# A change to a kernel

A Trainium2 kernel in raw Bass. Each change is traced through the code before it is run; then its result is given, and at the end why.

## The inputs

From the reference program:

~~~python
kernel_name = 'mk_conv_seq_d4_conv_nhwc96_r2_2deded'
~~~

The reference program's inputs, by name, type and shape:

~~~text
x: float32 [8, 64, 64, 48]
L0_conv_w_qkv: float32 [48, 144]
L0_conv_b_qkv: float32 [144]
L0_conv_w_ln: float32 [48, 48]
L0_conv_b_ln: float32 [48]
L0_conv_bn_gamma: float32 [48]
L0_conv_bn_beta: float32 [48]
L0_conv_bn_mean: float32 [48]
L0_conv_bn_var: float32 [48]
L0_conv_w1: float32 [1, 1, 96, 96]
L0_conv_b1: float32 [96]
L0_conv_w2: float32 [3, 3, 96, 96]
L0_conv_b2: float32 [96]
L0_conv_w3: float32 [1, 1, 96, 48]
L0_conv_b3: float32 [48]
L1_conv_dw_kernel: float32 [3, 3, 1, 48]
L1_conv_dw_bias: float32 [48]
L1_conv_pw_kernel: float32 [1, 1, 48, 48]
L1_conv_pw_bias: float32 [48]
L1_conv_gamma: float32 [48]
L1_conv_beta: float32 [48]
L1_conv_moving_mean: float32 [48]
L1_conv_moving_var: float32 [48]
L2_conv_Wr: float32 [48, 4]
L2_conv_br: float32 [4]
L2_conv_Wpw: float32 [4, 48, 192]
L2_conv_bpw: float32 [4, 192]
L2_conv_Wdw: float32 [4, 3, 3, 192]
L2_conv_bdw: float32 [4, 192]
L2_conv_Wpwl: float32 [4, 192, 48]
L2_conv_bpwl: float32 [4, 48]
L2_conv_g1: float32 [192]
L2_conv_b1: float32 [192]
L2_conv_m1: float32 [192]
L2_conv_v1: float32 [192]
L2_conv_g2: float32 [192]
L2_conv_b2: float32 [192]
L2_conv_m2: float32 [192]
L2_conv_v2: float32 [192]
L2_conv_g3: float32 [48]
L2_conv_b3: float32 [48]
L2_conv_m3: float32 [48]
L2_conv_v3: float32 [48]
L3_conv_dw_kernel: float32 [3, 3, 1, 48]
L3_conv_dw_bias: float32 [48]
L3_conv_pw_kernel: float32 [1, 1, 48, 48]
L3_conv_pw_bias: float32 [48]
L3_conv_gamma: float32 [48]
L3_conv_beta: float32 [48]
L3_conv_moving_mean: float32 [48]
L3_conv_moving_var: float32 [48]
~~~

## The kernel

This version passes the check below. Parts that the changes do not touch are left out, as marked.

~~~python
from contextlib import ExitStack
import concourse.bass as bass
from concourse import mybir
F32 = mybir.dt.float32
F32R = mybir.dt.float32r
ALU = mybir.AluOpType
ACT = mybir.ActivationFunctionType
AX = mybir.AxisListType
IMAGES, H, W, C = 8, 64, 64, 48
C2 = 2 * C
TOKENS = H * W
PAIRS = H // 2
HALF = TOKENS // 2
STEP = 2
RUN = PAIRS // STEP
EXPERTS = 4
M = 192
M1 = 128
M2 = M - M1
TAPS = 9
WP = W + 2
BANK = 512
CHUNKS = TOKENS // BANK
PCHUNKS = HALF // BANK
ROWS = BANK // W
Q_AT, X_AT, ONE_AT, K_AT, TOK = 0, C, 2 * C, 2 * C + 1, 3 * C + 1
ODD_AT = 64
P2 = ODD_AT + C
# ... lines 29 to 39 left out
U_ROWS = U_WDW + EXPERTS * TAPS
Y_DW, Y_DWB, Y_B1, Y_B3 = 0, 2 * TAPS, 2 * TAPS + 2, 2 * TAPS + 4
Y_ALL = Y_B3 + 1
E_BOTTOM, E_OTHER, E_ALL = M1, M1 + M2, M1 + 3 * M2
SPARE = ODD_AT - C
# ... lines 45 to 48 left out
X_LOADS, STORES = 3 * STEP, 2 * STEP
Y1_BUFFERS = 3
PIECES = 4
# ... lines 52 to 58 left out
        sem, each, nth = self.readers[k - 2]
# ... lines 60 to 66 left out
        self.sem, self.each = sem, each
    def begin(self, engine, image):
        self.engine, self.image, self.k = engine, image, 0
# ... lines 70 to 75 left out
def columns(ap, offset, dims):
    return bass.AP(ap.tensor, ap.offset + offset, [list(ap.ap[0])] + [list(d) for d in dims])
# ... lines 78 to 80 left out
def conv_chain_kernel(nc, a, out):
    ctx = ExitStack()
    with ctx:
        def sb(name, shape, dt=F32):
            return ctx.enter_context(nc.sbuf_tensor(name, shape, dt))
        def sem(name):
            return ctx.enter_context(nc.semaphore(name))
# ... lines 88 to 104 left out
        w2_h, w2_l = sb("w2_h", [128, TAPS, C2], F32R), sb("w2_l", [C2, TAPS, C2], F32R)
# ... lines 106 to 114 left out
        s1, s2, u, r = (sb(n, [128, k, 2 * RUN]) for n, k in (("s1", 2), ("s2", 1), ("u", 2), ("r", 1)))
# ... lines 116 to 120 left out
        dyn = sb("dyn", [128, Y_ALL])
        routed = sb("routed", [P2, M])
        wk, mean_b = routed[0:C2, :], routed[:, 0:128]
        ew_h, ew_l = (sb(n, [C2, E_ALL], F32R) for n in ("ew_h", "ew_l"))
        mixed = sb("mixed", [128, 2 * C])
        pk = mixed[:, :].rearrange("p (c f) -> p c f", c=2)
        prod = mixed[:, 0:Y_ALL * EXPERTS].rearrange("p (y e) -> p y e", e=EXPERTS)
        pc = sb("pc", [128, 3, C])
# ... lines 129 to 136 stand in the diff
        v = sb("v", [P2, 2, BANK])
        a_parts = {n: sb(f"a_parts{n}", [128, 2, PAIRS + 2, WP], F32R) for n in (L1, L3)}
        a_h, a_l = ({n: a_parts[n][0:P2, part, :, :] for n in (L1, L3)} for part in range(2))
        b_parts = y1_parts[:, :, 1:PAIRS + 1, :]
        x2 = [sb(f"x2_{name}", [C2, HALF], F32R) for name in ("even", "odd")]
        x2_h, x2_l = (y1_parts[0:P2, part, PAIRS + 1:H + 1, 1:W + 1] for part in range(2))
        h1a = sb("h1a", [128, H + 2, WP])
        h1b = sb("h1b", [128, PAIRS + 2, WP])
        dwa = sb("dwa", [128, H, W])
        dwb = sb("dwb", [128, PAIRS, W])
# ... lines 147 to 152 left out
        def scratch(partitions, width):
            at = scratch_used[0]
            scratch_used[0] += width
            assert scratch_used[0] <= (H + 2) * WP
            return h1a_flat[0:partitions, at:at + width]
# ... lines 158 to 167 left out
        w2_f, wt_f = scratch(128, TAPS * C2), scratch(P2, 6 * C2)
        w2_two_f, w2_one_f = scratch(128, 3 * C2), scratch(128, 3 * C2)
        col96, colm = scratch(P2, T_ROWS), scratch(128, 2 * U_ROWS).rearrange("p (c u) -> p c u", c=2)
        banks = [ctx.enter_context(nc.psum_tensor(f"bank{n}", [128, BANK], F32)) for n in range(8)]
# ... lines 172 to 185 left out
        xq_ready, y1_slope, y1_max, y1h_ready, y1l_ready, y1l_last = (
            sem(n) for n in ("xq_ready", "y1_slope", "y1_max", "y1h_ready", "y1l_ready", "y1l_last"))
# ... lines 188 to 191 left out
        tap1_ready, edge_cleared = sem("tap1_ready"), sem("edge_cleared")
        last_third_copied, thirds_copied = sem("last_third_copied"), [sem(f"thirds_copied{p}") for p in range(PIECES)]
        diag_ready, taps_done = sem("diag_ready"), sem("taps_done")
        h1b_ready, h1a_ready, h2_ready = (sem(n) for n in ("h1b_ready", "h1a_ready", "h2_ready"))
        v3_ready, ah3_ready, al3_ready = (sem(n) for n in ("v3_ready", "ah3_ready", "al3_ready"))
        sync_waits = sem("sync_waits")
        outc_ready, ot_ready, stored = sem("outc_ready"), sem("ot_ready"), sem("stored")
        attn_chain, attn2_chain = Chain(sem("attn_chain"), 5), Chain(sem("attn2_chain"), 2)
# ... lines 200 to 206 stand in the diff
                      + [(gt_ready, 2, 2), (w1_ready, 1, 1)]
                      + [(xq_ready, CHUNKS, n + 1) for n in range(CHUNKS)])
        B_W3, B_L1, B_RW, B_HALO, B_E = 0, (4, 5, 6, 7), 8, 9, 10
        ring_b = Ring(banks[2:4], [(v_ready, PCHUNKS, n + 1) for n in range(PCHUNKS)]
                      + [(x2_ready, PCHUNKS, n + 1) for n in range(PCHUNKS)]
                      + [(rwz_ready, 1, 1), (h1b_ready, 6, 2)]
                      + [(h1b_ready, 6, n + 3) for n in range(4)] + [(h1a_ready, 8, n + 1) for n in range(8)])
        C_1, C_2 = 0, 8
        ring_c = Ring(banks[4:6], [(y1_max, CHUNKS, n + 1) for n in range(CHUNKS)]
                      + [(y2_ready, CHUNKS, n + 1) for n in range(CHUNKS)])
        D_P, D_L3, D_OUT = 0, (4, 5, 7, 9), (6, 8, 10, 11)
        ring_d = Ring(banks[6:8], [(ah3_ready, PCHUNKS, n + 1) for n in range(PCHUNKS)]
                      + [(outc_ready, PCHUNKS, 1), (outc_ready, PCHUNKS, 2), (ot_ready, 4, 1), (outc_ready, PCHUNKS, 3),
                         (ot_ready, 4, 2), (outc_ready, PCHUNKS, 4), (ot_ready, 4, 3), (ot_ready, 4, 4)], first_free=True)
# ... lines 221 to 230 stand in the diff
                r0 = n * UNIT_ROWS
                return h1b, dwb[:, r0:r0 + UNIT_ROWS, :], 1, r0
            r0 = (n - OTHER_UNITS) * UNIT_ROWS
            return h1a, dwa[:, r0:r0 + UNIT_ROWS, :], 0, r0
# ... lines 235 to 250 stand in the diff
        tap_diag = tok[:, :, :, :].rearrange("p b i c -> p (b i c)")[:, 0:TAPS * 128]
        loads, first_loads = [], []
        def load(dst, src):
            loads.append((dst, src))
        def both(table, r0, rows, src):
            return columns(table[r0:r0 + rows, :], 0, [[ODD_AT, 2], [1, C]]), twice(src)
# ... lines 257 to 285 left out
        for par in range(2):
            half, apart = slice(par * C, (par + 1) * C), slice(par * ODD_AT, par * ODD_AT + C)
            for n, name in ((L1, "L1_conv_pw_kernel"), (L3, "L3_conv_pw_kernel")):
                load(columns(pw[n][apart, :], 0, [[ODD_AT, 2], [1, C]]), twice(a[name].rearrange("a b i o -> (a b i) o")))
            wpw_src = a["L2_conv_Wpw"].rearrange("e c m -> c e m")
            load(wpw[half, :, :], wpw_src)
# ... lines 292 to 301 left out
        for r0, rows, src in ((U_BPW, EXPERTS, a["L2_conv_bpw"]), (U_BDW, EXPERTS, a["L2_conv_bdw"]),
                              (U_WDW, EXPERTS * TAPS, a["L2_conv_Wdw"].rearrange("e h w m -> (e h w) m"))):
            load(tab192[r0:r0 + rows, :], src)
        cleared_tiles = [w1b, w2_one_f, tab96, w3p, pw[L1], pw[L3], wr]
        def y1_tokens(k):
            return y1[:, k % Y1_BUFFERS, :].rearrange("p (j w) -> p j w", w=W)
        def y1_view(tile, k):
            r0 = 1 + 2 * ROWS * (k // 2) + k % 2
            return tile[:, r0:r0 + 2 * ROWS - 1:2, 1:W + 1]
        def tokens(at, outer=()):
            return columns(tok[:, :, :, :], at, [*outer, [TOK, 2 * RUN], [1, C]])
        def token(par, i, at, n):
            return tok[:, par, i, at:at + n]
        def after(engine, semaphore, value):
            if not isinstance(value, int) or value > 0:
                engine.wait_ge(semaphore, value)
        marks = {}
        H1B_WRITES, H1A_WRITES = 6, 8
        POOL_CHUNKS = CHUNKS - 1
# ... lines 321 to 325 left out
        def _(dve):
# ... lines 327 to 346 left out
            def fold_norm(inv, shift, gamma, mean, beta):
                step(nc.vector.reciprocal(inv, inv))
                step(nc.vector.tensor_tensor(inv, inv, gamma, ALU.mult))
                step(nc.vector.tensor_tensor(shift, inv, mean, ALU.mult))
# ... lines 351 to 358 left out
            for at in (0, ODD_AT):
                step(nc.vector.tensor_scalar(bn_fold[:, at:at + C], ident[0:C + 1, 0:C], inv0[:, 0:1], None, ALU.mult))
            step(nc.vector.tensor_copy(bn_fold[:, P2:P2 + 1], ident[0:C + 1, C:C + 1]))
            step(nc.vector.tensor_copy(bn_fold[0:C, P2:P2 + 1], shift96[0:C, L0:L0 + 1]), "bn_fold")
            for at in (0, ODD_AT):
                step(nc.vector.tensor_copy(twin[at:at + C, :], ident[at:at + C, at:at + C]))
# ... lines 365 to 367 left out
            step(nc.vector.tensor_reduce(qk_mean[:, :], qk, axis=AX.X, op=ALU.add))
            step(nc.vector.tensor_scalar(qk_mean[:, :], qk_mean[:, :], -1.0 / C, None, ALU.mult))
            step(nc.vector.tensor_tensor(wqk[:, :].rearrange("p (s c) -> p s c", s=2), qk,
                                         columns(qk_mean[:, :], 0, [[1, 2], [0, C]]), ALU.add))
            for par in range(2):
                step(nc.vector.tensor_scalar(qkw[:, par * C2:(par + 1) * C2], wqk[:, :], mask_token[:, par:par + 1], None, ALU.mult))
# ... lines 374 to 377 left out
            step(nc.vector.tensor_tensor(p1b[:, C2:C2 + 1], banks[4][0:C, C:C + 1], col0[0:C, Z_BLN:Z_BLN + 1], ALU.add), "p1")
# ... lines 379 to 381 left out
            step(nc.vector.tensor_scalar(b2s[:, :], b2c[:, :], SLOPE, None, ALU.mult), "attention")
            def prepare_conv2():
                dve.wait_ge(w2_loaded, 16 * W2_LOADS)
                w2_src = w2_f.rearrange("p (t o) -> p t o", t=TAPS)
# ... lines 386 to 389 left out
                for tile, rows in ((y1_parts, H + 2), (a_parts[L1], PAIRS + 2), (a_parts[L3], PAIRS + 2)):
                    edge = tile[:, :, :, :].bitcast(F32)
                    step(nc.vector.memset(edge[:, :, 0:rows:rows - 1, :], 0.0))
# ... lines 393 to 399 left out
            def prepare_norms():
                dve.wait_ge(prep_pe, 10)
                step(nc.vector.tensor_copy(col96[:, :], banks[7][0:P2, 0:T_ROWS]))
                step(nc.vector.tensor_copy(colm[:, :, :], banks[6][:, 0:2 * 64].rearrange("p (c u) -> p c u", c=2)[:, :, 0:U_ROWS]), "columns")
                step(nc.vector.tensor_scalar_add(inv96[:, L1:], col96[:, T_VAR:T_VAR + 3], BN_EPS))
                step(nc.vector.tensor_scalar_add(invm[:, :, :], colm[:, :, U_VAR:U_VAR + 2], BN_EPS), "variances")
            def prepare_pairs():
# ... lines 407 to 409 left out
                step(nc.vector.tensor_scalar(norm1[:, 0:M1], ident[:, :], invm[:, 0, 0:1], None, ALU.mult))
                step(nc.vector.tensor_scalar(norm1[0:M2, M1:M], ident[0:M2, 0:M2], invm[0:M2, 1, 0:1], None, ALU.mult))
                step(nc.vector.tensor_scalar(norm3[:, :], ident[0:C, 0:C], inv96[0:C, L2:L2 + 1], None, ALU.mult))
                dve.wait_ge(prep_pe, 12)
                for n, (layer, s0, pwb) in enumerate(((L1, T_S1, T_PWB1), (L3, T_S3, T_PWB3))):
                    step(nc.vector.scalar_tensor_tensor(out=conv_bias[:, n:n + 1], in0=banks[7][0:P2, 64 + n:65 + n],
                                                        scalar=col96[:, pwb:pwb + 1], in1=inv96[:, layer:layer + 1],
                                                        op0=ALU.add, op1=ALU.mult))
                    step(nc.vector.tensor_tensor(conv_bias[:, n:n + 1], conv_bias[:, n:n + 1], shift96[:, layer:layer + 1], ALU.add))
                    step(nc.vector.tensor_tensor(wt_f.rearrange("p (k g o) -> p k g o", k=3, g=4),
                                                 columns(col96[:, :], s0, [[1, 3], [3, 4], [0, C]]),
                                                 columns(pw[layer][:, :], 0, [[0, 3], [0, 4], [1, C]]), ALU.mult))
                    own, beside = (wt_f.rearrange("p (k b g o) -> p k b g o", k=3, b=2, g=2)[:, :, b, :, :] for b in range(2))
                    for src, parts in ((own, [t[layer][0:P2, :, :] for t in (wt_h, wt_l)]),
                                       (beside, [t[:, :, :].bitcast(F32R) for t in wt_beside[layer]])):
                        hi, lo = (columns(t, 0, [[P2, 3], [ODD_AT, 2], [1, C]]) for t in parts)
# ... lines 426 to 428 left out
            def prepare_experts():
# ... lines 430 to 433 left out
                step(nc.vector.tensor_tensor(pick[:, ODD_AT:P2], ident[0:C2, 0:C], ident[0:C2, C:C2], ALU.add))
                dve.wait_ge(prep_pe, 15)
                step(nc.vector.tensor_tensor(wpw[:, :, :], wpw[:, :, :], columns(banks[7][0:C2, :], 192, [[0, EXPERTS], [1, M]]), ALU.mult))
                step(nc.vector.tensor_tensor(wpl[:, :, :, :].rearrange("p e c f -> p (e c) f"),
                                             wpl[:, :, :, :].rearrange("p e c f -> p (e c) f"),
                                             columns(banks[7][:, :], 128, [[0, 2 * EXPERTS], [1, C]]), ALU.mult))
                step(nc.vector.memset(mask_half[:, :], 0.0))
                for half in range(2):
                    step(nc.vector.memset(mask_half[half * M2:(half + 1) * M2, half:half + 1], 1.0))
                for c in range(2):
                    w_in = colm[:, c, U_WDW:U_ROWS].rearrange("p (e t) -> p t e", e=EXPERTS)
                    step(nc.vector.tensor_scalar(lin[:, Y_DW + c * TAPS:Y_DW + (c + 1) * TAPS, :], w_in,
                                                 invm[:, c, 1:2], None, ALU.mult))
                    step(nc.vector.tensor_scalar(lin[:, Y_DWB + c, :], colm[:, c, U_BDW:U_BDW + EXPERTS], invm[:, c, 1:2], None, ALU.mult))
                    step(nc.vector.tensor_scalar(lin[:, Y_B1 + c, :], colm[:, c, U_BPW:U_BPW + EXPERTS], invm[:, c, 0:1], None, ALU.mult))
                    step(nc.vector.tensor_copy(lin_const[:, Y_DWB + c:Y_DWB + c + 1], shiftm[:, c, 1:2]))
                    step(nc.vector.tensor_copy(lin_const[:, Y_B1 + c:Y_B1 + c + 1], shiftm[:, c, 0:1]))
                step(nc.vector.tensor_scalar(lin[0:P2, Y_B3, :], col96[:, T_BPWL:T_BPWL + EXPERTS], inv96[:, L2:L2 + 1], None, ALU.mult))
# ... lines 452 to 454 left out
            def norms_begin(image):
                attn_chain.begin(dve, image)
                dve.wait_ge(squared, 16 * image + 16)
                attn_chain(nc.vector.tensor_reduce(s1[:, :, :], tokens(Q_AT, [[K_AT - Q_AT, 2]]), axis=AX.X, op=ALU.add))
                attn_chain(nc.vector.tensor_scalar_add(s1[:, :, :], s1[:, :, :], 1e-7))
                nc.vector.reciprocal(u[:, :, :], s1[:, :, :]).then_inc(u_ready, 1)
                dve.wait_ge(q4_ready, image + 1)
                dve.wait_ge(u_ready, image + 1)
                attn_chain(nc.vector.tensor_reduce(s2[:, 0, :], q4.rearrange("p (n c) -> p n c", c=C), axis=AX.X, op=ALU.add))
                attn_chain(nc.vector.tensor_tensor(s2[:, 0, :], s2[:, 0, :], u[:, 0, :], ALU.mult))
                attn_chain(nc.vector.tensor_tensor(s2[:, 0, :], s2[:, 0, :], u[:, 0, :], ALU.mult))
                nc.vector.tensor_scalar_max(s2[:, 0, :], s2[:, 0, :], 1e-12).then_inc(norm_q, 1)
                attn_chain.end()
            def norms_end(image):
# ... lines 469 to 471 left out
                attn2_chain(nc.vector.tensor_tensor(r[:, 0, :], r[:, 0, :], u[:, 0, :], ALU.mult))
                q = tokens(Q_AT)
                nc.vector.tensor_tensor(q, q, columns(r[:, :, :], 0, [[1, 2 * RUN], [0, C]]), ALU.mult).then_inc(q_scaled, 1)
                attn2_chain.end()
            def sums_out(image):
                bank = ring_a.bank(A_G)
                dve.wait_ge(g_done, 2 * image + 2)
                for at in (0, ODD_AT):
                    nc.vector.tensor_copy(gs[at:at + C, :], bank[at:at + C, 0:SUMS]).then_inc(gs_ready, 1)
# ... lines 481 to 483 left out
                nc.vector.tensor_tensor(gm[:, :], both_parities, gram_mask[:, :], ALU.mult).then_inc(gt_ready, 1)
            def conv1_weights(image):
# ... lines 486 to 488 left out
                dve.wait_ge(root_k, image + 1)
                nc.vector.reciprocal(rk[:, :], rk[:, :]).then_inc(rk_ready, 1)
                dve.wait_ge(rk_ready, image + 1)
                nc.vector.tensor_scalar(w1_cur[0:C, :], bank[0:C, 0:C2], rk[:, 0:1], None, ALU.mult).then_inc(w1_ready, 1)
            def depthwise_at(image, place, steps=slice(None)):
# ... lines 494 to 515 stand in the diff
                bank = ring_b.bank(B_HALO)
                dve.wait_ge(expand_done, 13 * f + 1)
                for n, (half, r) in enumerate(((slice(0, M2), PAIRS + 1), (slice(M2, M1), 0))):
                    nc.vector.tensor_scalar(h1b[half, r, 1:W + 1], bank[half, n * W:(n + 1) * W],
                                            dyn[half, Y_B1 + 1:Y_B1 + 2], 0.0, ALU.add, ALU.max).then_inc(h1b_ready, 1)
            def h1b_rows(f, n):
                par, g = n % 2, n // 2
                r0 = 1 + 2 * ROWS * g + par
                dve.wait_ge(expand_done, 13 * f + n + 2)
                nc.vector.tensor_scalar(h1b[:, r0:r0 + 2 * ROWS - 1:2, 1:W + 1],
                                        ring_b.bank(B_E + n)[:, :].rearrange("p (j w) -> p j w", w=W),
                                        dyn[:, Y_B1 + 1:Y_B1 + 2], 0.0, ALU.add, ALU.max).then_inc(h1b_ready, 1)
            def conv1_out(image, f):
                if image is not None:
                    after(dve, l3_done, PCHUNKS * (image - 1))
                    after(dve, x2_copied, 16 * X2_COPIES * image)
# ... lines 532 to 534 left out
                for k in range(BEFORE, CHUNKS + 1):
# ... lines 536 to 541 left out
                    dve.wait_ge(y1_slope, CHUNKS * image + k)
                    bank, buffer = ring_c.bank(C_1 + k - 1)[0:C2, :], (k - 1) % Y1_BUFFERS
                    nc.vector.tensor_tensor(y1_view(y1_h, k - 1), bank.rearrange("p (j w) -> p j w", w=W), y1_tokens(k - 1), ALU.max).then_inc(y1h_ready, 1)
                    nc.vector.tensor_tensor(y1[:, buffer, :], bank, y1[:, buffer, :], ALU.max).then_inc(y1_max, 1)
                if image is not None:
                    dve.wait_ge(y1_max, CHUNKS * image + CHUNKS)
                    dve.wait_ge(y1h_ready, CHUNKS * image + CHUNKS)
                    nc.vector.tensor_tensor(y1_view(y1_l, CHUNKS - 1), y1_tokens(CHUNKS - 1),
                                            y1_view(y1_h, CHUNKS - 1).bitcast(F32), ALU.subtract).then_inc(y1l_last, 1)
            def conv2_out(f, back):
                for k in range(CHUNKS):
                    low = k // 2 - 1 if k >= 3 and k % 2 == 1 else None
                    if low is None:
                        depthwise_at(back, BY_CONV2 + k)
                    else:
                        depthwise_at(back, BY_CONV2 + k, steps=slice(0, 1))
                        l1_low_part(f, low)
                        depthwise_at(back, BY_CONV2 + k, steps=slice(1, None))
                    dve.wait_ge(y2_slope, CHUNKS * f + k + 1)
                    dst = y2[(k // 2) % 2][:, (k % 2) * BANK:(k % 2 + 1) * BANK]
                    nc.vector.scalar_tensor_tensor(out=dst, in0=ring_c.bank(C_2 + k)[0:C2, :],
                                                   scalar=b2c[:, 0:1], in1=dst,
                                                   op0=ALU.add, op1=ALU.max).then_inc(y2_ready, 1)
                    if k >= 2 and k % 2 == 0:
                        w3_out(f, k // 2 - 1)
            def w3_out(f, m):
# ... lines 568 to 570 left out
                nc.vector.scalar_tensor_tensor(
                    out=v[:, m % 2, :], in0=ring_b.bank(B_W3 + m)[0:P2, :], scalar=col0[:, Z_B3:Z_B3 + 1],
                    in1=xcm[0:P2, m * BANK:(m + 1) * BANK], op0=ALU.add, op1=ALU.add).then_inc(v_ready, 1)
# ... lines 574 to 576 left out
            def low_part(hi, lo, src, m):
                rows = slice(m * ROWS + 1, (m + 1) * ROWS + 1)
                return nc.vector.scalar_tensor_tensor(
                    out=lo[:, rows, 1:W + 1], in0=src[:, m % 2, :].rearrange("p (j w) -> p j w", w=W), scalar=0.0,
                    in1=hi[:, rows, 1:W + 1].bitcast(F32), op0=ALU.max, op1=ALU.subtract)
# ... lines 582 to 585 left out
            def x2_low_part(f, m):
                dve.wait_ge(x2h_ready, PCHUNKS * f + m + 1)
                rows = slice(m * ROWS, (m + 1) * ROWS)
                nc.vector.tensor_tensor(x2_l[:, rows, :], x2_m[:, m % 2, :].rearrange("p (j w) -> p j w", w=W),
                                        x2_h[:, rows, :].bitcast(F32), ALU.subtract).then_inc(x2l_ready, 1)
            def mean_out(f):
                dve.wait_ge(x2_ready, PCHUNKS * f + PCHUNKS)
                nc.vector.tensor_reduce(mean[:, :], msum[:, :], axis=AX.X, op=ALU.add).then_inc(mean_sum, 1)
                dve.wait_ge(mean_sum, f + 1)
                nc.vector.tensor_scalar(mean_b[:, :], ones[0:P2, :], mean[:, 0:1], 1.0 / TOKENS, ALU.mult, ALU.mult)\
                    .then_inc(mean_ready, 1)
            def route(f):
                dve.wait_ge(rw_done, f + 1)
                nc.vector.tensor_tensor(rwz[:, :], ring_b.bank(B_RW)[:, 0:EXPERTS], br[:, :], ALU.add).then_inc(rwz_ready, 1)
            def mix(chain, dst, src):
                chain(nc.vector.tensor_scalar(dst, src[:, 0, :], rw[0:dst.shape[0], 0:1], None, ALU.mult))
                for e in range(1, EXPERTS):
                    chain(nc.vector.scalar_tensor_tensor(out=dst, in0=src[:, e, :], scalar=rw[0:dst.shape[0], e:e + 1],
                                                         in1=dst, op0=ALU.mult, op1=ALU.add))
            def mix_weights(f):
                weight_chain.begin(dve, f)
                dve.wait_ge(rw_ready, f + 1)
                weight_chain(nc.vector.tensor_tensor(prod[:, :, :], lin[:, :, :], columns(rw[:, :], 0, [[0, Y_ALL], [1, EXPERTS]]), ALU.mult))
                weight_chain(nc.vector.tensor_reduce(dyn[:, :], prod[:, :, :], axis=AX.X, op=ALU.add))
                weight_chain(nc.vector.tensor_tensor(dyn[:, :], dyn[:, :], lin_const[:, :], ALU.add))
                mix(weight_chain, wk[:, :], wpw[:, :, :])
                parts = ((slice(0, M1), slice(0, M1)), (slice(E_OTHER, E_OTHER + M2), slice(M1, M)))
# ... lines 613 to 622 left out
                for half in range(2):
                    nc.vector.tensor_scalar(pc[:, 1 + half, :], pk[:, 1, :], mask_half[:, half:half + 1], None, ALU.mult)\
                        .then_inc(pc_ready, 1)
            def iteration(f, attn, back):
# ... lines 627 to 649 left out
                    norms_begin(attn)
                mix_weights(f)
                if attn is not None:
                    norms_end(attn)
                    sums_out(attn)
# ... lines 655 to 662 stand in the diff
            sums_out(0)
            conv1_weights(0)
            conv1_out(0, None)
            prepare_norms()
            prepare_pairs()
            iteration(0, 1, None)
            with dve.Fori(1, IMAGES - 1) as f:
                iteration(f, f + 1, f - 1)
            iteration(IMAGES - 1, None, IMAGES - 2)
            for m in range(PCHUNKS):
                l3_low_part(IMAGES - 1, m)
# ... lines 674 to 679 left out
        def load_x(sp, image):
            src = x_rows(image)
            wait(sp, xqt_done, CHUNKS * image)
            for at, of in ((X_AT, 0), (RUN * TOK + X_AT - ODD_AT, 0), (RUN * TOK + X_AT, 1)):
                for j in range(STEP):
                    dst = columns(tok[j * W:(j + 1) * W, :, :, :], at, [[TOK, RUN], [1, C]])
                    sp.dma_start(dst, src[of, j]).then_inc(x_loaded, 16)
        def copy_beside(sp, n, m):
            r0, rows = m * ROWS, ROWS
            rest = C - 2 * SPARE
            below, above = slice(r0 + 2, r0 + rows + 2), slice(r0, r0 + rows)
            here, behind = slice(r0, r0 + rows), slice(r0 + 1, r0 + rows + 1)
            own, dst = a_parts[n][:, :, :, :].bitcast(F32), b_parts.bitcast(F32)
            for to, frm in ((own[C:ODD_AT, :, behind, :], own[0:SPARE, :, below, :]),
                            (own[P2:128, :, behind, :], own[SPARE:2 * SPARE, :, below, :]),
                            (dst[0:rest, :, here, :], own[2 * SPARE:C, :, below, :]),
                            (dst[rest:APART, :, here, :], own[ODD_AT:P2, :, above, :])):
                to, frm = (t.rearrange("p a h w -> p a (h w)") for t in (to, frm))
                sp.dma_start(to, frm).then_inc(b_copied[n][m], 16)
            for to, frm in ((dst[APART:APART + rest, :, here, :], own[2 * SPARE:C, :, below, :]),
                            (dst[APART + rest:128, :, here, :], own[ODD_AT:P2, :, above, :])):
                to, frm = (t.rearrange("p a h w -> p a (h w)") for t in (to, frm))
                sp.dma_start(to[:, :, 1:], frm[:, :, :-1]).then_inc(b_copied[n][m], 16)
        def copy_thirds(sp, image):
            wait(sp, edge_cleared, image + 1)
            for p in range(PIECES):
                rows = slice(1 + p * H // PIECES, 1 + (p + 1) * H // PIECES)
                high, low = (y1_parts[:, part, rows, :].bitcast(F32).rearrange("p h w -> p (h w)") for part in range(2))
                wait(sp, y1l_ready, POOL_CHUNKS * image + min(2 * p + 2, POOL_CHUNKS))
# ... lines 709 to 714 left out
        def copy_x2(sp, f):
# ... lines 716 to 718 left out
            for par in range(2):
                for n, src in enumerate((x2_h, x2_l)):
                    sp.dma_start(x2[par][n * C:(n + 1) * C, :].bitcast(F32).rearrange("p (j w) -> p j w", w=W),
                                 src[par * ODD_AT:par * ODD_AT + C, :, :].bitcast(F32)).then_inc(x2_copied, 16)
        def store(sp, image):
            wait(sp, ot_ready, 4 * image + 4)
            dst = out[image].rearrange("(i j b) w c -> j b w i c", j=STEP, b=2)
            for j in range(STEP):
                src = ot[j * W:(j + 1) * W, :].rearrange("p (b i c) -> p b i c", b=2, c=C)
                for par in range(2):
                    sp.dma_start(dst[j, par], src[:, par]).then_inc(stored, 16)
        def beside_l1(sp, f):
            for m in range(PCHUNKS):
# ... lines 732 to 734 left out
                wait(sp, conv2_done, CHUNKS * f + m + 2)
# ... lines 736 to 744 left out
        def _(sp):
# ... lines 746 to 753 left out
            for tile, r0, src in ((w2_f, 0, w2_rows), (w2_f, C2, w2_rows[2 * THIRD:C2]),
                                  (w2_two_f, 0, w2_rows[0:2 * THIRD, 0:TAPS:3]), (w2_two_f, 2 * THIRD, w2_rows[THIRD:2 * THIRD, 1:TAPS:3]),
                                  (w2_two_f, C2, w2_rows[0:THIRD, 1:TAPS:3]), (w2_one_f, 0, w2_rows[0:2 * THIRD, 2:TAPS:3])):
# ... lines 757 to 763 left out
            for n in (L1, L3):
                for src, tile in zip(wt_beside[n], (wt_h[n], wt_l[n])):
                    dst = tile[:, :, :].bitcast(F32)
                    rest = C - 2 * SPARE
                    for to, frm in ((dst[C:ODD_AT, 0:3, :], src[0:SPARE, :, :]), (dst[P2:128, 0:3, :], src[SPARE:2 * SPARE, :, :]),
                                    (dst[0:rest, 3:5, :], src[2 * SPARE:C, 1:3, :]), (dst[rest:APART, 3:5, :], src[ODD_AT:P2, 1:3, :]),
                                    (dst[APART:APART + rest, 3, :], src[2 * SPARE:C, 0, :]),
                                    (dst[APART + rest:128, 3, :], src[ODD_AT:P2, 0, :])):
# ... lines 772 to 784 left out
            with sp.Fori(1, IMAGES - 1) as f:
                iteration(f, f + 1, f - 1)
            iteration(IMAGES - 1, None, IMAGES - 2)
            beside_l3(sp, IMAGES - 1, IMAGES)
            store(sp, IMAGES - 1)
            sp.wait_ge(stored, 16 * STORES * IMAGES)
        @block.gpsimd
        def _(pool):
# ... lines 793 to 799 left out
            def scale_k(image):
                pool.wait_ge(squared, 16 * image + 16)
                pool.wait_ge(u_ready, image + 1)
                k = tokens(K_AT)
                nc.gpsimd.tensor_tensor(k, k, columns(u[:, :, :], 2 * RUN, [[1, 2 * RUN], [0, C]]), ALU.mult).then_inc(k_scaled, 1)
            def split_y1(image):
                for k in range(POOL_CHUNKS):
                    pool.wait_ge(y1h_ready, CHUNKS * image + k + 1)
# ... lines 808 to 818 stand in the diff
            pe.wait_ge(masks_ready, 4)
            nc.tensor.matmul(banks[0][ODD_AT:P2, 0:Z_ROWS], tab0[:, :], ident[0:Z_ROWS, 0:Z_ROWS], start=True, stop=True)
            nc.tensor.matmul(banks[0][0:C, 0:Z_ROWS], tab0[:, :], ident[0:Z_ROWS, 0:Z_ROWS], start=True, stop=True).then_inc(prep_pe, 1)
            pe.wait_ge(prep_dve, marks["bn_fold"])
            nc.tensor.matmul(banks[2][0:P2 + 1, 0:3 * C], bn_fold[:, :], wqkv[:, :], start=True, stop=True).then_inc(prep_pe, 1)
            nc.tensor.matmul(banks[3][0:C, 0:C + 1], wqkv[:, 2 * C:3 * C], bn_fold[:, ODD_AT:], start=True, stop=True).then_inc(prep_pe, 1)
# ... lines 825 to 832 left out
            def prepare_columns():
# ... lines 834 to 836 left out
                for half in range(2):
                    nc.tensor.matmul(banks[6][half * M2:(half + 1) * M2, 64:64 + U_ROWS], tab192[:, M1:M],
                                     ident[0:U_ROWS, 0:U_ROWS], start=True, stop=True).then_inc(prep_pe, 1)
            def prepare_biases():
                pe.wait_ge(prep_dve, marks["columns"])
# ... lines 842 to 844 left out
            def transpose_x(image, chunks):
                for n in chunks:
# ... lines 847 to 849 left out
                    for m in range(4):
                        i = 4 * n + m
                        both_rows = columns(tok[:, :, :, :], (RUN + i) * TOK + X_AT - ODD_AT, [[1, P2]])
# ... lines 853 to 864 left out
            def attention_sums(image):
                bank = ring_a.take(pe, image, A_G)
                pe.wait_ge(k_scaled, image + 1)
                for i in range(RUN):
                    for par, at in enumerate((0, ODD_AT)):
                        last = nc.tensor.matmul(bank[at:at + C, 0:SUMS], token(par, i, K_AT, C), token(par, i, X_AT, SUMS),
# ... lines 871 to 881 left out
            def conv1(image, f):
                for k in range(BEFORE, CHUNKS + 1):
                    if image is not None and 0 <= k < CHUNKS:
# ... lines 885 to 892 left out
                    if image is not None and k > 0:
# ... lines 894 to 896 left out
                        pe.wait_ge(xq_ready, CHUNKS * image + k)
# ... lines 898 to 901 left out
            def conv2(image):
                pe.wait_ge(edge_cleared, image + 1)
                for k in range(CHUNKS):
                    bank = ring_c.take(pe, image, C_2 + k)
                    piece = min((k + 1) // 2, PIECES - 1)
                    def pixels(kh, kw):
                        return slice(k * ROWS + kh, k * ROWS + kh + ROWS), slice(kw, kw + W)
                    if k + 2 <= CHUNKS:
                        pe.wait_ge(y1h_ready, CHUNKS * image + k + 2)
                    for t in range(TAPS):
                        rows, cols = pixels(t // 3, t % 3)
                        nc.tensor.matmul(bank[0:C2, :], w2_l[:, t, :], y1_h[:, rows, cols], start=t == 0, stop=False)
                    if k % 2 == 1 or k == 0:
                        pe.wait_ge(last_third_copied, 16 * (PIECES * image + piece + 1))
                    for t in range(TAPS):
                        rows, cols = pixels(t // 3, t % 3)
                        nc.tensor.matmul(bank[0:C2, :], w2_h[:, t, :], y1_parts[:, 0, rows, cols], start=False, stop=False)
                    if k % 2 == 1 or k == 0:
                        pe.wait_ge(thirds_copied[piece], 32 * (image + 1))
                    for kh in range(3):
                        for wgt, kw in ((w2_two, 0), (w2_one, 2)):
                            rows, cols = pixels(kh, kw)
                            last = nc.tensor.matmul(bank[0:C2, :], wgt[:, kh, :], y1_parts[:, 1, rows, cols],
# ... lines 925 to 928 left out
            def w3(image, m):
                bank = ring_b.take(pe, image, B_W3 + m)
                pe.wait_ge(y2_ready, CHUNKS * image + 2 * m + 2)
                rows = y2[m % 2].rearrange("p (j b w) -> p j b w", b=2, w=W)
                for par in range(2):
                    last = nc.tensor.matmul(bank[par * ODD_AT:(par + 1) * ODD_AT, :], w3p[:, :], rows[:, :, par, :], start=True, stop=True)
                    last.then_inc(w3_done, 1)
            def pair_conv(image, layer, ring, places, done, chunks):
                for m in chunks:
                    bank = ring.take(pe, image, places[m])
                    pe.wait_ge(b_copied[layer][m], 16 * B_COPIES * (image + 1))
                    rows = slice(m * ROWS, (m + 1) * ROWS)
                    for n, (wgt, part) in enumerate(((wt_h, 0), (wt_l, 0), (wt_h, 1))):
                        own, beside = a_parts[layer][:, part, 1:PAIRS + 1, :], b_parts[:, part, :, :]
                        for kw in range(3):
                            nc.tensor.matmul(bank[0:P2, :], wgt[layer][:, kw, :], own[:, rows, kw:kw + W],
                                             start=n + kw == 0, stop=False)
                        nc.tensor.matmul(bank[0:P2, :], wgt[layer][:, 3, :], beside[:, rows, 1:W + 1], start=False, stop=False)
                        last = nc.tensor.matmul(bank[0:P2, :], wgt[layer][:, 4, :], beside[:, rows, 2:W + 2], start=False, stop=n == 2)
                    last.then_inc(done, 1)
# ... lines 949 to 952 left out
            def expand_rows(out_ap, at, par, rows, start, stop):
# ... lines 954 to 956 left out
            def expand_halo(image):
# ... lines 958 to 960 left out
                half = PAIRS // 2
                expand_rows(bank[:, 0:W], E_OTHER, 0, slice(half, half + 1), True, True)
                expand_rows(bank[:, W:2 * W], E_BOTTOM, 1, slice(half - 1, half), True, True).then_inc(expand_done, 1)
# ... lines 964 to 970 left out
            def last_taps(image):
                pe.wait_ge(diag_ready, TAPS)
                for n, b in enumerate(PE_BANKS):
                    pe.wait_ge(h1a_ready, H1A_WRITES * image + 2 * (((n + 1) * ROWS + 1) // (2 * ROWS) + 1))
# ... lines 975 to 979 left out
            def project(image, chunks, last_image=False):
                for m in chunks:
# ... lines 982 to 989 left out
                    pe.wait_ge(h2_ready, UNITS * image + finished)
                    first = dwa[:, :, :].rearrange("p (j b) w -> p j b w", b=2)[:, m * ROWS:(m + 1) * ROWS]
                    m2 = m % 2
                    other = dwb[:, :, :].rearrange("p (j b) w -> p j b w", b=2)[:, m2 * ROWS:(m2 + 1) * ROWS]
                    pixels = slice(m * BANK, (m + 1) * BANK)
# ... lines 995 to 1020 left out
            def iteration(f, attn, back):
# ... lines 1022 to 1027 left out
                else:
# ... lines 1029 to 1031 left out
                    for n in range(2):
                        rows, cols = slice(0, (M1, M2)[n]), slice(n * M1, (M1, M)[n])
                        nc.tensor.matmul(banks[7][0:C2, 192 + cols.start:192 + cols.stop], ones[rows, 0:C2], norm1[rows, cols],
# ... lines 1035 to 1069 left out
            with pe.Fori(1, IMAGES - 1) as f:
                iteration(f, f + 1, f - 1)
            iteration(IMAGES - 1, None, IMAGES - 2)
            last_taps(IMAGES - 1)
            project(IMAGES - 1, range(PCHUNKS), last_image=True)
            l3_and_out(IMAGES - 1)
            out_tokens(IMAGES - 1, (PCHUNKS - 1,))
        @block.scalar
        def _(act):
# ... lines 1079 to 1081 left out
            def x_out(image, chunks):
                for n in chunks:
                    act.wait_ge(xt_done, 4 * image + n + 1)
                    nc.scalar.activation(xcm[0:P2, n * BANK:(n + 1) * BANK], ring_a.bank(A_XT + n)[0:P2, :], ACT.Copy)\
                        .then_inc(xcm_ready, 1)
            def scores_out(image, groups):
                for n in groups:
                    act.wait_ge(qk_done, 8 * image + n + 1)
                    src = ring_a.bank(A_QK + n)[:, 0:4 * C2].rearrange("p (m b s c) -> p m b s c", m=2, b=2, s=2)
                    for s, at in enumerate((Q_AT, K_AT)):
                        dst = columns(tok[:, :, :, :], 2 * n * TOK + at, [[TOK, 2], [RUN * TOK, 2], [1, C]])
# ... lines 1093 to 1102 left out
            def conv1_slope(image, f):
                for k in range(BEFORE, CHUNKS + 1):
                    if image is not None and 0 <= k < CHUNKS:
                        act.wait_ge(xqt_done, CHUNKS * image + k + 1)
                        if k >= 2:
                            act.wait_ge(conv1_done, CHUNKS * image + k - 1)
                        nc.scalar.activation(xq[0:C2, k % 2, :], ring_a.bank(A_XQ + k)[0:C2, :], ACT.Copy).then_inc(xq_ready, 1)
                    if image is not None and k > 0:
                        act.wait_ge(conv1_done, CHUNKS * image + k)
                        if k > Y1_BUFFERS:
                            act.wait_ge(y1l_ready, POOL_CHUNKS * image + k - Y1_BUFFERS)
                        else:
                            after(act, y1l_last, image)
                        nc.scalar.activation(y1[:, (k - 1) % Y1_BUFFERS, :], ring_c.bank(C_1 + k - 1)[0:C2, :], ACT.Copy, scale=SLOPE)\
                            .then_inc(y1_slope, 1)
                    for n in expand_beside[k] if f is not None else ():
                        if n >= 4:
                            h1a_rows(f, n)
            def first_tap(image, n):
                _, dst, c, _ = unit(n)
                if n == PE_UNITS[0]:
# ... lines 1124 to 1132 stand in the diff
                    first_tap(back, 2)
                    first_tap(back, 3)
                for k in range(CHUNKS):
                    act.wait_ge(conv2_done, CHUNKS * f + k + 1)
                    after(act, w3_done, 2 * (PCHUNKS * f + k // 2 - 1))
                    if k == 2:
                        act.wait_ge(y1l_ready, POOL_CHUNKS * (f + 1))
                        act.wait_ge(y1l_last, f + 1)
                    nc.scalar.activation(y2[(k // 2) % 2][:, (k % 2) * BANK:(k % 2 + 1) * BANK],
                                         ring_c.bank(C_2 + k)[0:C2, :], ACT.Identity, bias=b2s[:, 0:1], scale=SLOPE)\
                        .then_inc(y2_slope, 1)
# ... lines 1144 to 1150 stand in the diff
            def l1_high_part(f, m):
                act.wait_ge(v_ready, PCHUNKS * f + m + 1)
                high_part(a_h[L1], v, m).then_inc(ah1_ready, 1)
            def high_part(hi, src, m):
                return nc.scalar.activation(hi[:, m * ROWS + 1:(m + 1) * ROWS + 1, 1:W + 1],
                                            src[:, m % 2, :].rearrange("p (j w) -> p j w", w=W), ACT.Relu)
            def project_affine(b, l1_images, m):
# ... lines 1158 to 1162 left out
                src, bias = ring_d.bank(D_P + m)[0:P2, :], dyn[0:P2, Y_B3:Y_B3 + 1]
                nc.scalar.activation(v[:, m % 2, :], src, ACT.Relu, bias=bias).then_inc(v3_ready, 1)
                nc.scalar.activation(a_h[L3][:, m * ROWS + 1:(m + 1) * ROWS + 1, 1:W + 1],
                                     src.rearrange("p (j w) -> p j w", w=W), ACT.Relu, bias=bias).then_inc(ah3_ready, 1)
            def l1_out(f, chunks):
                for m in chunks:
# ... lines 1169 to 1171 left out
                    nc.scalar.activation(x2_m[:, m % 2, :], ring_b.bank(B_L1[m])[0:P2, :], ACT.Identity,
# ... lines 1173 to 1175 left out
                    nc.scalar.activation(x2_h[:, m * ROWS:(m + 1) * ROWS, :], x2_m[:, m % 2, :].rearrange("p (j w) -> p j w", w=W), ACT.Copy)\
# ... lines 1177 to 1180 left out
            def l3_out(b, chunks):
                for m in chunks:
                    act.wait_ge(l3_done, PCHUNKS * b + m + 1)
                    nc.scalar.activation(outc[:, m * BANK:(m + 1) * BANK], ring_d.bank(D_L3[m])[0:P2, :], ACT.Identity,
# ... lines 1185 to 1189 left out
            def tokens_out(b, chunks):
                for n in chunks:
                    act.wait_ge(outt_done, 4 * b + n + 1)
                    src = columns(ring_d.bank(D_OUT[n])[:, :], 0, [[ODD_AT, 2], [P2, 4], [1, C]])
                    dst = columns(ot, 4 * n * C, [[RUN * C, 2], [C, 4], [1, C]])
                    nc.scalar.activation(dst, src, ACT.Copy).then_inc(ot_ready, 1)
            def h1a_rows(f, n):
                par, g = n % 2, (n - 4) // 2
                r0 = 1 + 2 * ROWS * g + par
                act.wait_ge(expand_done, 13 * f + n + 2)
                nc.scalar.activation(h1a[:, r0:r0 + 2 * ROWS - 1:2, 1:W + 1],
                                     ring_b.bank(B_E + n)[:, :].rearrange("p (j w) -> p j w", w=W), ACT.Relu,
                                     bias=dyn[:, Y_B1:Y_B1 + 1]).then_inc(h1a_ready, 1)
            def iteration(f, attn, back):
# ... lines 1204 to 1219 left out
                if back is not None:
                    finish_unit(back, 4)
                    finish_unit(back, 5)
# ... lines 1223 to 1243 left out
                for t in range(TAPS) if attn is None else ():
                    nc.scalar.activation(tap_diag[:, t * 128:(t + 1) * 128], ident[:, :], ACT.Copy,
                                         scale=dyn[:, Y_DW + t:Y_DW + t + 1]).then_inc(diag_ready, 1)
# ... lines 1247 to 1257 left out
            iteration(0, 1, None)
            with act.Fori(1, IMAGES - 1) as f:
                iteration(f, f + 1, f - 1)
            iteration(IMAGES - 1, None, IMAGES - 2)
            act.wait_ge(h1a_ready, H1A_WRITES * IMAGES)
# ... lines 1263 to 1275 stand in the diff
            l3_and_tokens_out(IMAGES - 1, range(1, PCHUNKS))
            tokens_out(IMAGES - 1, (PCHUNKS - 1,))
def kernel(**inputs):
    import numpy as _np
    import concourse.bacc as _bacc
    from concourse import mybir as _mybir
# ... lines 1282 to 1288 left out
    out = nc.dram_tensor("out_dram", (IMAGES, H, W, C), _mybir.dt.float32, kind="ExternalOutput").ap()
    conv_chain_kernel(nc, args, out)
    return _run(nc, [arrays], core_ids=[0]).results[0]["out_dram"]
~~~

## The check

Each version is built for the chip and then run in the instruction-level simulator with its race detector on. The run must end, and the outputs must be finite and agree with the reference within bounds. A version can fail by a data race, a semaphore race, a deadlock, NaN or inf, wrong values, a read of memory that it has not written, or a refusal by the build. The simulator fills memory that was never written with NaN and refuses most reads of bytes that still belong to an earlier tile.

## Change 1, to the kernel above

~~~diff
--- before.py
+++ after.py
@@ -129,8 +129,8 @@
         tok = sb("tok", [128, 2, RUN, TOK])
         xcm = sb("xcm", [P2 + 1, RUN * 128])
         xq = sb("xq", [C2 + 1, 2, BANK])
-        y1_buffers = sb("y1", [P2, Y1_BUFFERS, BANK])
-        y1, x2_m = y1_buffers[0:C2, :, :], y1_buffers[:, 0:2, :]
+        y1_buffers = sb("y1", [128, Y1_BUFFERS, BANK])
+        y1, x2_m = y1_buffers[0:C2, :, :], y1_buffers[0:P2, 0:2, :]
         y1_parts = sb("y1_parts", [128, 2, H + 2, WP], F32R)
         y1_h, y1_l = (y1_parts[0:C2, part, :, :] for part in range(2))
         y2 = [t[0:C2, 0:2, :].rearrange("p a n -> p (a n)") for t in (xq, y1)]
@@ -200,7 +200,7 @@
         weight_chain = Chain(sem("weight_chain"), 11)
         rk_ready, mean_sum, pc_ready = sem("rk_ready"), sem("mean_sum"), sem("pc_ready")
         project_weight_chain = Chain(sem("project_weight_chain"), 4)
-        tap_step = sem("tap_step")
+        tap_step, pool_tap, pool_times = sem("tap_step"), sem("pool_tap"), sem("pool_times")
         A_XT, A_QK, A_G, A_M2, A_XQ = 0, 4, 12, 13, 14
         ring_a = Ring(banks[0:2], [(xcm_ready, 4, n + 1) for n in range(4)]
                       + [(squared, 16, 2 * n + 2) for n in range(8)]
@@ -221,10 +221,15 @@
         UNIT_ROWS = 2 * ROWS
         OTHER_UNITS = PAIRS // UNIT_ROWS
         UNITS = OTHER_UNITS + H // UNIT_ROWS
-        FIRST_STEPS, PAIR_STEPS = 2 * TAPS, 2 * (TAPS - 1)
-        TAP_STEPS = FIRST_STEPS + (UNITS - 2) // 2 * PAIR_STEPS
+        POOL_UNIT, POOL_TAPS = 1, 2 * TAPS
+        pool_product = y1_buffers[:, Y1_BUFFERS - 1, :].rearrange("p (j w) -> p j w", w=W)
+        def in_turn(*units):
+            return [(n, t) for t in range(TAPS) for n in units if t > 0 or n < OTHER_UNITS]
+        STEPS = in_turn(0, 2) + in_turn(3, 4) + in_turn(5)
+        LAST_STEPS = in_turn(0, 4) + in_turn(5)
+        TAP_STEPS = len(STEPS)
         BY_CONV1, BY_CONV2, BY_PROJECT = 0, CHUNKS, 2 * CHUNKS
-        steps_at = (0,) * CHUNKS + (7, 4, 4, 4, 4, 4, 4, 4) + (1, 1, 6, 7)
+        steps_at = (0,) * CHUNKS + (6, 4, 4, 4, 4, 3, 4, 4) + (1, 1, 3, 3)
         assert sum(steps_at) == TAP_STEPS
         def unit(n):
             if n < OTHER_UNITS:
@@ -235,16 +240,8 @@
         def tap_input(n, t):
             src, _, _, r0 = unit(n)
             return src[:, r0 + t // 3:r0 + t // 3 + UNIT_ROWS, t % 3:t % 3 + W]
-        def tap_of_step(s):
-            if s < FIRST_STEPS:
-                return s % 2, s // 2
-            pair, rest = divmod(s - FIRST_STEPS, PAIR_STEPS)
-            return 2 + 2 * pair + rest % 2, 1 + rest // 2
-        def last_step(n):
-            return FIRST_STEPS + n // 2 * PAIR_STEPS - 1 + n % 2
-        def finished_at(place):
-            done = sum(steps_at[:place])
-            return [n for n in range(UNITS) if done < last_step(n) <= done + steps_at[place]]
+        def last_step(n, order=STEPS):
+            return order.index((n, TAPS - 1)) + 1
         PE_UNITS = (2, 3)
         PE_CHUNKS = len(PE_UNITS) * UNIT_ROWS * W // BANK
         PE_BANKS = (0, 1, 4, 5)
@@ -494,22 +491,23 @@
                 if image is not None:
                     done = sum(steps_at[:place])
                     chosen = range(done, done + steps_at[place])[steps]
-                    depthwise(image, chosen.start, chosen.stop)
-            def depthwise(image, s0, s1, skipped=0):
-                for s in range(s0, s1):
-                    n, t = tap_of_step(s)
+                    depthwise(image, STEPS, chosen, 1)
+            def depthwise(image, order, chosen, first_of_act):
+                for s in chosen:
+                    n, t = order[s]
                     _, dst, c, _ = unit(n)
                     weight = dyn[:, Y_DW + c * TAPS + t:Y_DW + c * TAPS + t + 1]
                     if s == 0:
                         after(dve, stored, 16 * STORES * image)
                         dve.wait_ge(h1b_ready, H1B_WRITES * (image + 1))
                     if n >= 2 and t == 1:
-                        dve.wait_ge(tap1_ready, (UNITS - 2) * image + n - 1 - (len(PE_UNITS) if skipped else 0))
+                        dve.wait_ge(tap1_ready, (UNITS - 2) * image + n - first_of_act)
                     if t == 0:
                         nc.vector.tensor_scalar(dst, tap_input(n, 0), weight, dyn[:, Y_DWB + c:Y_DWB + c + 1],
                                                 ALU.mult, ALU.add).then_inc(tap_step, 1)
                     else:
-                        dve.wait_ge(tap_step, TAP_STEPS * image + s - 1 - skipped)
+                        if (n, t - 1) in order:
+                            dve.wait_ge(tap_step, TAP_STEPS * image + order.index((n, t - 1)) + 1)
                         nc.vector.scalar_tensor_tensor(out=dst, in0=tap_input(n, t), scalar=weight,
                                                        in1=dst, op0=ALU.mult, op1=ALU.add).then_inc(tap_step, 1)
             def halo_out(f):
@@ -655,8 +653,7 @@
                     conv1_weights(attn)
                 conv1_out(attn, f)
                 if attn is None:
-                    depthwise(f, 0, FIRST_STEPS)
-                    depthwise(f, FIRST_STEPS + PAIR_STEPS, TAP_STEPS, skipped=PAIR_STEPS)
+                    depthwise(f, LAST_STEPS, range(len(LAST_STEPS)), 1 + len(PE_UNITS))
             prepare_conv2()
             norms_begin(0)
             norms_end(0)
@@ -808,11 +805,33 @@
                     pool.wait_ge(y1_max, CHUNKS * image + k + 1)
                     nc.gpsimd.tensor_tensor(y1_view(y1_l, k), y1_tokens(k), y1_view(y1_h, k).bitcast(F32),
                                             ALU.subtract).then_inc(y1l_ready, 1)
+            def unit_taps(image, y1_images):
+                _, dst, c, _ = unit(POOL_UNIT)
+                pool.wait_ge(y1l_ready, POOL_CHUNKS * y1_images)
+                after(pool, stored, 16 * STORES * image)
+                pool.wait_ge(h1b_ready, H1B_WRITES * (image + 1))
+                def everywhere(at):
+                    return columns(dyn[:, :], at, [[0, ROWS], [0, W]])
+                for t in range(TAPS):
+                    for half in range(2):
+                        rows, done = slice(half * ROWS, (half + 1) * ROWS), 2 * t + half
+                        if done > 0:
+                            pool.wait_ge(pool_tap, POOL_TAPS * image + done)
+                        nc.gpsimd.tensor_tensor(pool_product, tap_input(POOL_UNIT, t)[:, rows, :], everywhere(Y_DW + c * TAPS + t),
+                                                ALU.mult).then_inc(pool_times, 1)
+                        pool.wait_ge(pool_times, POOL_TAPS * image + done + 1)
+                        sum_so_far = dst[:, rows, :] if t > 0 else everywhere(Y_DWB + c)
+                        nc.gpsimd.tensor_tensor(dst[:, rows, :], sum_so_far, pool_product, ALU.add).then_inc(pool_tap, 1)
             scale_k(0)
             split_y1(0)
-            with pool.Fori(1, IMAGES) as image:
+            scale_k(1)
+            split_y1(1)
+            with pool.Fori(2, IMAGES) as image:
+                unit_taps(image - 2, image)
                 scale_k(image)
                 split_y1(image)
+            unit_taps(IMAGES - 2, IMAGES)
+            unit_taps(IMAGES - 1, IMAGES)
         @block.tensor
         def _(pe):
             pe.wait_ge(norm_loaded, 16 * NORM_LOADS)
@@ -1124,9 +1143,12 @@
                     act.wait_ge(h1a_ready, H1A_WRITES * (image + 1))
                 nc.scalar.activation(dst, tap_input(n, 0), ACT.Identity, bias=dyn[:, Y_DWB + c:Y_DWB + c + 1],
                                      scale=dyn[:, Y_DW + c * TAPS:Y_DW + c * TAPS + 1]).then_inc(tap1_ready, 1)
-            def finish_unit(image, n, skipped=0):
+            def finish_unit(image, n, order=STEPS):
                 _, dst, _, _ = unit(n)
-                act.wait_ge(tap_step, TAP_STEPS * image + last_step(n) - skipped)
+                if n == POOL_UNIT:
+                    act.wait_ge(pool_tap, POOL_TAPS * (image + 1))
+                else:
+                    act.wait_ge(tap_step, TAP_STEPS * image + last_step(n, order))
                 nc.scalar.activation(dst, dst, ACT.Relu).then_inc(h2_ready, 1)
             def conv2_slope(f, back):
                 if back is not None:
@@ -1144,7 +1166,7 @@
                     if back is not None:
                         for n in {2: (4,), 3: (5,)}.get(k, ()):
                             first_tap(back, n)
-                        for n in finished_at(BY_CONV2 + k):
+                        for n in {5: (0, 1), 6: (2,), 7: (3,)}.get(k, ()):
                             finish_unit(back, n)
                     if k >= 2 and k % 2 == 0:
                         l1_high_part(f, k // 2 - 1)
@@ -1263,13 +1285,13 @@
             for n in range(OTHER_UNITS + len(PE_UNITS), UNITS):
                 first_tap(IMAGES - 1, n)
             for n in range(OTHER_UNITS):
-                finish_unit(IMAGES - 1, n)
+                finish_unit(IMAGES - 1, n, LAST_STEPS)
             for n, b in enumerate(PE_BANKS):
                 act.wait_ge(taps_done, n + 1)
                 nc.scalar.activation(dwa[:, n * ROWS:(n + 1) * ROWS, :], banks[b][:, :].rearrange("p (j w) -> p j w", w=W),
                                      ACT.Relu, bias=dyn[:, Y_DWB:Y_DWB + 1]).then_inc(h2_ready, 1)
             for n in range(OTHER_UNITS + len(PE_UNITS), UNITS):
-                finish_unit(IMAGES - 1, n, skipped=PAIR_STEPS)
+                finish_unit(IMAGES - 1, n, LAST_STEPS)
             for m in range(PCHUNKS):
                 project_affine(IMAGES - 1, IMAGES, m)
             l3_out(IMAGES - 1, (0,))
~~~

### Trace

1. Hunks in order.
- `y1_buffers` goes from P2 = 112 to 128 partitions; `x2_m` is now cut to `[0:P2, 0:2, :]`.
- Two semaphores are added, `pool_tap` and `pool_times`.
- `STEPS`, `LAST_STEPS` and `steps_at` replace the step arithmetic. `POOL_UNIT` is 1 and `pool_product` is y1 buffer 2.
- `tap_of_step` and `finished_at` go; `last_step` takes an order.
- `depthwise` takes an order, a range and `first_of_act`; the `tap_step` wait becomes conditional.
- The last image's two `depthwise` calls become one.
- gpsimd gets `unit_taps`, and its loop now starts at 2.
- `finish_unit` waits on `pool_tap` for unit 1; the finish table is `{5: (0, 1), 6: (2,), 7: (3,)}`; the tail uses `LAST_STEPS`.

2. Constants. ROWS = 512/64 = 8, UNIT_ROWS = 16, OTHER_UNITS = 32/16 = 2, UNITS = 2 + 4 = 6. `in_turn(0, 2)` gives 9 + 8 = 17 entries, `in_turn(3, 4)` 16 and `in_turn(5)` 8, so TAP_STEPS = 41. `steps_at` has 8 + 8 + 4 places and sums to 33 + 8 = 41, so the assert holds. LAST_STEPS has 17 + 8 = 25 entries. Units 0 and 2 to 5 are covered in STEPS; units 0, 4 and 5 in LAST_STEPS, with 2 and 3 on the tensor engine.

3. Vector order. STEPS runs (0,0), (0,1), (2,1), (0,2), (2,2) … (0,8) at 15, (2,8) at 16, (3,1) at 17, (4,1) at 18 … (3,8) at 31, (4,8) at 32, (5,1) at 33 … (5,8) at 40. Does each add wait for its own previous tap? (0,1) waits for count 1, (0,2) at index 3 for 2, (4,8) at 32 for index 30 + 1 = 31, (5,8) for 40. Each is exactly the producer. (2,1) has no (2,0) in the order, so only `tap1_ready` holds it. The value is `4 * image + 2 - 1`, which is the first ACTIVATE's increment, and `first_tap(back, 2)` runs first. Units 3, 4, 5 give 2, 3, 4. In the last image `first_of_act` is 3, so unit 4 waits for 28 + 1 and unit 5 for 28 + 2, matching the two calls over `range(4, 6)`. Closed.

4. Could vector and scalar engines block each other? Steps finished after conv2 places are 6, 10, 14, 18, 22, 25, 29, 33. (4,1) is in place k = 4, while `first_tap(back, 4)` comes at scalar k = 2. (5,1) is in the first project place, while its first tap comes at k = 3. `finish_unit` 0 needs 16, reached at vector k = 3; unit 2 needs 17, also k = 3; unit 3 needs 32, reached at k = 7 before that trip's `y2_slope` wait. In that trip `l1_low_part(f, 2)` stands after one step; its producer `l1_high_part(f, 2)` is issued at scalar k = 6. Unit 4 needs 33, reached at k = 7; unit 5 needs 41 after the project places. No cycle there. The tail waits for 287 + 16, 287 + 17 and 287 + 25, all within 25 steps.

5. gpsimd order: scale/split 0, scale/split 1, then for image = 2..7 `unit_taps(image - 2, image)`, scale, split; then taps 6 and 7. Does conv1 of f + 1 starve? In iteration f the engine must do taps f - 1 and then scale f + 1. Taps f - 1 need `y1l_ready` 7(f + 1), which are splits 0..f, already issued; `h1b_ready` 6f, from iteration f - 1; and `stored` 64(f - 1). The vector engine waits for that same `stored` value at its s == 0, in conv2 of f, before any of the `norms_begin(f + 1)` work that `scale_k(f + 1)` needs through `u_ready`. So gpsimd is not asked for more before that store. For f = 1 it is taps 0 with `y1l_ready` 14. In iteration 7, taps 6 need 56 = 7 * 8 and `h1b_ready` 42. Taps 7 need `h1b_ready` 48, from `conv1_out(None, 7)`. No cycle is found.

6. Inside `unit_taps`: 18 pairs. Pair `done` first waits for `pool_tap` 18·image + done, so the earlier add has finished reading `pool_product`; the multiply increments `pool_times`, and the add waits for 18·image + done + 1. The add reads rows of `dst` written by pair done - 2, covered by the first wait. The Trainium skill warns that consecutive Pool instructions are no barrier between cores; each dependent pair here has a semaphore wait. The first trip takes `everywhere(Y_DWB + 1)`, column 19, with weights at 9 + t, matching c = 1. Last pair: done = 17, final count 18(image + 1), which `finish_unit` awaits.

7. Operands: tap input rows from r0 = 16, half windows [128, 8, 64]; the greatest h1b row is 16 + 2 + 15 = 33 of 34, greatest column 65 of 66. `pool_product` is 512 = 8 × 64. `everywhere` is [128] with two zero steps, in dyn's 128 partitions. All are fp32 in SBUF, which GpSimd may access; none is in PSUM. The reservation for y1 does not grow, since the allocator keeps those bytes on all 128 partitions.

8. `pool_product` against y1. Other users of buffer 2 are conv1 chunks 2 and 5; `y2` and `x2_m` are limited to buffers 0 and 1. Before taps: `split_y1` of chunk 5 waited for `y1h_ready` and `y1_max`, so the vector accesses are over, and `y1l_ready` 7·y1_images ends gpsimd's own reads. After taps: does the scalar write at k = 3 of conv1 image f + 1 wait for gpsimd? Its own waits are `conv1_done` and `y1l_last`. The scalar engine passed `act.wait_ge(pool_tap, POOL_TAPS * (image + 1))` at conv2 k = 5 of iteration f. The scalar iteration's call order is left out; but conv1 overwrites the y1 parts that conv2 f reads, and the vector iteration prints `conv1_out` after `mix_weights(f)`, so conv2's place is earlier. Closed by that wait.

9. Taps 7 follow taps 6 with no `pool_tap` wait at done = 0. Can the multiply overwrite a product still being read? The wait `h1b_ready` 48 depends on the vector engine after `rw_ready` of image 7, which follows the scalar engine's `pool_tap` 126 wait at conv2 k = 5. Ordered.

10. New reads of dyn and h1b. dyn is written through `weight_chain` before the h1b writes, whose `h1b_ready` gpsimd awaits in full. dyn is next written after `rw_ready` of the following image, beyond the scalar engine's wait on `pool_tap`. h1b is next written after `expand_done` of that image. The vector engine reaches those writes after `mix_weights(f)`, which waits for the same `rw_ready`, so Pool's reads are finished. The clearing of h1b's edge columns is in left-out lines.

11. dwb rows 16 to 31: earlier image's project and any `ot` sharing are closed by `after(pool, stored, 16 * STORES * image)`. The relu in place is after the last `pool_tap`; the tensor engine's read is after `h2_ready`, whose order 0, 1, 2, 3, 4, 5 stays as under the old table (0, 1 at k = 3; 2, 3 at k = 7).

12. Forecast: no fault met. The riskiest new access is `pool_product` in y1 buffer 2, closed by `finish_unit`'s `pool_tap` wait ahead of conv1's next scalar write. Left over are the unseen iteration bodies and h1b edge clearing. The version should pass.

Verdict before the run: it passes the check (chance of passing: 88 in 100).

### Result

The version passed the check.

## Why change 1 passed

A near version failed with a data race:

~~~text
RaceCondition: Single-core race (core 0)
WRITE(y1) without proper synchronization with prior op READ(y1) which is Pool instruction #24, but this WRITE is only synchronized with Pool instructions through #22.
Prior Instruction I-1947 :  PL TensorTensor wait:S[y1_max]>=14 out=[dt.float32r@y1_parts_set+6601:[[8712, 96], [132, 8], [1, 64]]] in=[dt.float32@y1_set+1024:[[1536, 96], [1, 512]], dt.float32@y1_parts_set+2245:[[8712, 96], [132, 8], [1, 64]]] op=AluOpType.subtract  update:S[y1l_ready]++1
[cut]
~~~

From that version to this one:

~~~diff
--- before.py
+++ after.py
@@ -806,6 +806,7 @@
                     nc.gpsimd.tensor_tensor(y1_view(y1_l, k), y1_tokens(k), y1_view(y1_h, k).bitcast(F32),
                                             ALU.subtract).then_inc(y1l_ready, 1)
-            def unit_taps(image):
+            def unit_taps(image, y1_images):
                 _, dst, c, _ = unit(POOL_UNIT)
+                pool.wait_ge(y1l_ready, POOL_CHUNKS * y1_images)
                 after(pool, stored, 16 * STORES * image)
                 pool.wait_ge(h1b_ready, H1B_WRITES * (image + 1))
@@ -827,9 +828,9 @@
             split_y1(1)
             with pool.Fori(2, IMAGES) as image:
-                unit_taps(image - 2)
+                unit_taps(image - 2, image)
                 scale_k(image)
                 split_y1(image)
-            unit_taps(IMAGES - 2)
-            unit_taps(IMAGES - 1)
+            unit_taps(IMAGES - 2, IMAGES)
+            unit_taps(IMAGES - 1, IMAGES)
         @block.tensor
         def _(pe):
~~~

The place that could most easily have broken is the first multiply of `unit_taps`. It overwrites `pool_product`, which is y1 buffer 2, after `split_y1` has read that buffer on the same engine.

The message names that read: `y1_max` >= 14 is 8·1 + 5 + 1, so image 1, chunk 5, and `y1_set+1024` is 2·512, buffer 2. It does not name the writer. The differing lines make it likely the multiply of `unit_taps(0)`. In the near version that call was held by `h1b_ready` only, because its `stored` wait asks for 0 on the loop's first trip and holds nothing, and the checker counted Pool as ordered only through #22.

The added `pool.wait_ge(y1l_ready, POOL_CHUNKS * y1_images)` waits here for 7·2 = 14, the count after all splits of images 0 and 1. That covers the read.

The deciding rule is that Pool's issue order does not prove that an earlier Pool instruction is complete; a semaphore wait does. The message applies it to this pair. The GPSIMD skill page states it for partitions that a different core wrote. Both operands here start at partition 0, so whether the near version would harm a chip is not run.

The next write of buffer 2, by the scalar engine, is held by its `pool_tap` wait in `finish_unit`, as far as the printed order shows.

The trace in hindsight. Step 8 decided it: "`y1l_ready` 7·y1_images ends gpsimd's own reads" is the very line that separates the two versions, though step 12 ranked the scalar overwrite of the same buffer as the riskiest. The counts recompute: 41 and 25 steps, 33 + 8, 287 + 25, 56, 126. Steps 5, 8, 9 and 10 rested on left-out iteration bodies, the producer of `rw_ready` or the edge clearing of h1b. The pass settles those doubts for the simulator.

To carry over. When an added GpSimd instruction reuses a buffer that earlier GpSimd instructions read, check for a wait or an explicit drain that covers the last of those reads, such as a wait on the semaphore those reads increment, counted to the last of them; issue order on that engine does not satisfy the checker.
